# A change to a kernel

A Trainium2 kernel in raw Bass. Each change is traced through the code before it is run; then its result is given, and at the end why.

## The inputs

From the reference program:

~~~python
kernel_name = 'mk_conv_seq_d1_conv_nhwc512_08b3f2'
_drawn_inputs = setup_inputs
def setup_inputs(seed: int = 0):
    np.random.seed(seed)
    _w = jnp.asarray
    def _rec_inputs():
        import jax
        import jax.numpy as jnp
        _gk = jax.random.key(seed)
        x = 7.22e-05 + 1 * jax.random.normal(jax.random.fold_in(_gk, 1), (16, 32, 32, 512), jnp.float32)
        return x
    x = _rec_inputs()
    def _L0_conv_setup():
        import jax, jax.numpy as jnp
        import numpy as np
        CH = 512
        HEADS = 8
        HEAD_CH = 64
        HIDDEN = HEADS * HEAD_CH
        GROUPS = 32
        EPS = 1e-05
        def group_norm(x, scale, offset):
            b, h, w, c = x.shape
            xg = x.reshape(b, h, w, GROUPS, c // GROUPS)
            mean = jnp.mean(xg, axis=(1, 2, 4), keepdims=True)
            var = jnp.var(xg, axis=(1, 2, 4), keepdims=True)
            xg = (xg - mean) * jax.lax.rsqrt(var + EPS)
            return xg.reshape(b, h, w, c) * scale + offset
        key = jax.random.key(seed)
        ks = jax.random.split(key, 6)
        x = jax.random.normal(ks[0], (16, 32, 32, CH), dtype=jnp.float32)
        gn_scale = jnp.ones((CH,), dtype=jnp.float32)
        gn_offset = jnp.zeros((CH,), dtype=jnp.float32)
        w_qkv = jax.random.normal(ks[1], (CH, 3 * HIDDEN), dtype=jnp.float32) * 0.02
        w_out = jax.random.normal(ks[2], (HIDDEN, CH), dtype=jnp.float32) * 0.02
        b_out = jax.random.normal(ks[3], (CH,), dtype=jnp.float32) * 0.02
        return {'x': x, 'gn_scale': gn_scale, 'gn_offset': gn_offset, 'w_qkv': w_qkv, 'w_out': w_out, 'b_out': b_out}
    _L0_conv_all = _L0_conv_setup()
    _L0_conv_in = {k: v for k, v in _L0_conv_all.items() if k in ('gn_scale', 'gn_offset', 'w_qkv', 'w_out', 'b_out', )}
    del _L0_conv_all
    return {
        "x": x,
        "L0_conv_gn_scale": _L0_conv_in["gn_scale"],
        "L0_conv_gn_offset": _L0_conv_in["gn_offset"],
        "L0_conv_w_qkv": _L0_conv_in["w_qkv"],
        "L0_conv_w_out": _L0_conv_in["w_out"],
        "L0_conv_b_out": _L0_conv_in["b_out"],
    }
def setup_inputs(seed=0):
    import zlib
    import numpy as np
    out = dict(_drawn_inputs(seed))
    spreads = {'L0_conv_gn_scale': (1.0, 0.6), 'L0_conv_gn_offset': (0.0, 0.742)}
    factors = {'L0_conv_b_out': 3.014}
    for name, (base, spread) in spreads.items():
        noise = np.random.default_rng([zlib.crc32(name.encode()), seed]).standard_normal(out[name].shape)
        drawn = base * np.exp(spread * noise) if base else spread * noise
        out[name] = jnp.asarray(drawn.astype(out[name].dtype))
    for name, factor in factors.items():
        out[name] = (out[name] * factor).astype(out[name].dtype)
    return out
~~~

## The kernel

This version passes the check below. Parts that the changes do not touch are left out, as marked.

~~~python
import numpy as np
import concourse.bass as bass
from concourse import mybir
from contextlib import ExitStack
F32, F16, I32 = mybir.dt.float32, mybir.dt.float16, mybir.dt.int32
ACT = mybir.ActivationFunctionType
ALU = mybir.AluOpType
AX = mybir.AxisListType
P = 128
B, TOK, CH = 16, 1024, 512
HEADS, HD = 8, 64
GROUP = 16
EPS = 1e-5
CC = CH // P
TB = TOK // P
HALF = 512
VW = 130
LO = HD + 1
UNITS = 64
TOP = 2.0 ** 14
ROWC = 2.0 ** 15
SHIFT_UP = 8 * float(np.log(2.0))
EXPONENT = 0x7F800000
RSQRT_GUESS = float(0x5F3759DF)
NEWTON = 3
# ... lines 26 to 91 stand in the diff
def conv_attention(nc, x, gamma, beta, w_qkv, w_out, b_out, out):
    x_blocks = x.rearrange("b h w c -> (b h w) c").rearrange("(n p) c -> n p c", p=P)
    out_blocks = out.rearrange("b h w c -> (b h w) c").rearrange("(n p) c -> n p c", p=P)
    ctx = ExitStack()
    with ctx:
        def sb(name, shape, dt):
            return ctx.enter_context(nc.sbuf_tensor(name, shape, dt))
        def ps(name, shape, dt):
            return ctx.enter_context(nc.psum_tensor(name, shape, dt))
        def sem(name):
            return ctx.enter_context(nc.semaphore(name))
        ident32 = sb("ident32", [P, P], F32)
        ident16 = sb("ident16", [P, P], F16)
        group_mean = sb("group_mean", [P, P], F32)
# ... lines 106 to 108 left out
        wq = sb("wq", [P, 2, CC, 3 * CH], F16)
        wo = sb("wo", [P, 2, CC, CH], F16)
        red = sb("red", [P, 8], F32)
        top = sb("top", [P, 8], F32)
        pw = sb("pw", [P, 8], F32)
        sc = sb("sc", [P, 8], F32)
        inv = sb("inv", [P, 8], F32)
        tot = sb("tot", [P, 8], F32)
        cns = sb("cns", [P, 4], F32)
# ... lines 118 to 121 left out
        x_in = sb("x_in", [P, 2, CH], F32)
# ... lines 123 to 127 left out
        mv = sb("mv", [P, CC, 2], F32)
        gn = sb("gn", [P, 16, CC], F32)
        gmean, dev, dev2, vd, veps, half_v, three_halves, half_bits, root, a_c, ma_c, b_c, ah, bh, az, bz = (
            gn[:, i, :] for i in range(16))
        nt = sb("nt", [P, 2, CC], F32)
        xn = sb("xn", [P, 2, CC, TOK], F16)
        K1 = sb("K1", [P, 4, TOK], F16)
        K2 = sb("K2", [P, 4, TOK], F16)
        Q1 = sb("Q1", [P, 4, TOK], F16)
        Q2 = sb("Q2", [P, 4, TOK], F16)
        V = sb("V", [P, TB, 10, VW], F16)
        mx = sb("mx", [P, 2, TB, 2], F32)
        mx8 = sb("mx8", [P, TB], F32)
        ms = sb("ms", [P, 2, TB], F16)
# ... lines 142 to 147 left out
        O32 = sb("O32", [P, 2, TB, P], F32)
        OT = sb("OT", [P, 2, CC, TOK], F16)
        res = sb("res", [P, 4, CH], F32)
        w_stage = work[:, :].rearrange("p (c n) -> p c n", c=CC)
        wo_stage = P32[:, :, :].rearrange("p a b -> p (a b)").rearrange("p (c n) -> p c n", c=CC)
        w_abs = xn[:, :, :, :].rearrange("p a c n -> p (a c n)")[:, 0:CC * 3 * CH].rearrange(
# ... lines 154 to 160 stand in the diff
        const_ready = sem("const_ready")
        maxima_in = sem("maxima_in")
        maxima_out = sem("maxima_out")
        setup_step = sem("setup_step")
        bound_in = sem("bound_in")
        bound_out = sem("bound_out")
        setup_done = sem("setup_done")
        x_loaded = [sem(f"x_loaded{i}") for i in range(2)]
        res_loaded = [sem(f"res_loaded{i}") for i in range(4)]
        res_biased = sem("res_biased")
        stored = [sem(f"stored{i}") for i in range(4)]
# ... lines 172 to 177 stand in the diff
        dev_ready = sem("dev_ready")
        guess_ready = sem("guess_ready")
        newton_step = sem("newton_step")
        coef_ready = sem("coef_ready")
        silu_ready = sem("silu_ready")
        xn_f32 = sem("xn_f32")
        xn_hi = sem("xn_hi")
        xn_lo = sem("xn_lo")
        v_moved = sem("v_moved")
        mx8_ready = sem("mx8_ready")
        shift_ready = sem("shift_ready")
        scores_ready = sem("scores_ready")
        exp_done = sem("exp_done")
        lo_dve = sem("lo_dve")
        lo_pool = sem("lo_pool")
        pv_done = sem("pv_done")
        pv_lo_out = sem("pv_lo_out")
        pv_out = sem("pv_out")
        o_normed = sem("o_normed")
        block = ctx.enter_context(nc.Block())
        @block.sync
        def _(sp):
# ... lines 200 to 205 left out
            def load_x(image, t, filled):
                src = x_blocks[bass.ds(sp.snap(image * TB + t), 1)].rearrange("o p c -> p (o c)")
                wait(sp, side_filled, filled)
                sp.dma_start(x_in[:, t % 2, :], src).then_inc(x_loaded[t % 2], 16)
            def load_res(image, t):
                src = x_blocks[bass.ds(sp.snap(image * TB + t), 1)].rearrange("o p c -> p (o c)")
                wait(sp, stored[t % 4], 32 * image + 16 * (t // 4))
                sp.dma_start(res[:, t % 4, :], src).then_inc(res_loaded[t % 4], 16)
            def store(image, t, drained):
                dst = out_blocks[bass.ds(sp.snap(image * TB + t), 1)].rearrange("o p c -> p (o c)")
# ... lines 216 to 222 stand in the diff
                for u in range(16):
                    for use in side_uses(s, u, first, last):
# ... lines 225 to 240 stand in the diff
                for s in (1, 2, 3):
                    step(b, s, now)
                step(b + 1, 0, now)
            now = cnt.later(B - 1)
            for s in (1, 2, 3):
                step(B - 1, s, now, last=True)
# ... lines 247 to 253 stand in the diff
                sp.wait_ge(stored[t], 32 * B)
        @block.gpsimd
        def _(pool):
            nc.gpsimd.memset(ident32[:], 0.0).then_inc(const_ready, 1)
            nc.gpsimd.memset(group_mean[:], 1.0 / GROUP).then_inc(const_ready, 1)
# ... lines 259 to 286 left out
            def low_xn(image, c):
                pool.wait_ge(xn_hi, 4 * image + c + 1)
                nc.gpsimd.tensor_tensor(xn[:, 1, c, :], xT[:, c, :], xn[:, 0, c, :], ALU.subtract
                                        ).then_inc(xn_lo, 1)
            def add_bias(image, t):
                pool.wait_ge(res_loaded[t % 4], 32 * image + 16 * (t // 4) + 16)
                nc.gpsimd.tensor_tensor(res[:, t % 4, :], res[:, t % 4, :], bias[:], ALU.add
                                        ).then_inc(res_biased, 1)
            def low_probs(b, v):
                pool.wait_ge(exp_done, UNITS * b + v + 1)
                wait(pool, pv_done, UNITS * b + v - 3)
                nc.gpsimd.tensor_tensor(Pl[:, v % 4, :], P32[:, v % 2, :], Ph[:, v % 4, :], ALU.subtract
                                        ).then_inc(lo_pool, 1)
            def normalise(b, half):
                pool.wait_ge(pv_out, 16 * b + half + 1)
                pair, hh, q = half // 4 % 4, half // 2 % 2, half % 2
# ... lines 303 to 305 left out
            def step(b, s, first=False, last=False):
                for u in range(16):
                    v = 16 * s + u
                    if v % 2 == 0 and not (first and v == 0):
# ... lines 310 to 321 stand in the diff
            for c in range(CC):
                low_xn(0, c)
            step(0, 0, first=True)
            with pool.Fori(0, B - 1) as b:
# ... lines 326 to 331 left out
            normalise(B - 1, 15)
            for t in range(4, 8):
                add_bias(B - 1, t)
        @block.scalar
# ... lines 336 to 360 stand in the diff
                act.wait_ge(coef_ready, image + 1)
                wait(act, xn_f32, 4 * image + c)
                nc.scalar.activation(z, xT[:, c, :], ACT.Identity, scale=az[:, c:c + 1], bias=bz[:, c:c + 1])
                nc.scalar.activation(th, xT[:, c, :], ACT.Tanh, scale=ah[:, c:c + 1], bias=bh[:, c:c + 1]
                                     ).then_inc(silu_ready, 1)
            def exponentials(b, v):
                act.wait_ge(scores_ready, UNITS * b + v + 1)
                if v % 2 == 0:
                    wait(act, lo_dve, 32 * b + v // 2)
                else:
                    wait(act, lo_pool, 32 * b + v // 2)
                nc.scalar.activation(P32[:, v % 2, :], ST[:, v % 2, :], ACT.Exp, scale=cns[:, 0:1])
                wait(act, pv_done, UNITS * b + v - 3)
                nc.scalar.activation(Ph[:, v % 4, :], ST[:, v % 2, :], ACT.Exp, scale=cns[:, 0:1]
                                     ).then_inc(exp_done, 1)
            def low_sums(b, half):
                act.wait_ge(pv_done, UNITS * b + 4 * half + 4)
                wait(act, pv_out, 16 * b + half - 1)
                nc.scalar.activation(pv_lo[:, half % 2].rearrange("p (a q) d -> p a q d", a=2),
                                     pv_blocks[:, :, :, LO:LO + HD], ACT.Copy).then_inc(pv_lo_out, 1)
# ... lines 381 to 393 stand in the diff
                if use[0] == "var":
                    for c in range(CC):
                        silu_parts(0, c)
            step(0, 0, cnt, first=True)
            with act.Fori(0, B - 1) as b:
                now = cnt.later(b)
# ... lines 400 to 402 left out
            now = cnt.later(B - 1)
# ... lines 404 to 409 left out
        def _(dve):
# ... lines 411 to 436 left out
            nc.vector.tensor_reduce(red[:, 2:3], bound[:], AX.X, ALU.max).then_inc(maxima_in, 1)
# ... lines 438 to 447 left out
            nc.vector.tensor_scalar(bound16[:], bound[:], sc[:, 2:3], None, ALU.mult).then_inc(bound_in, 1)
# ... lines 449 to 451 left out
            scale_of(sc[:, 3:6], inv[:, 3:6], top[:, 3:6])
            then(nc.vector.tensor_scalar(tot[:, 0:3], inv[:, 3:6], inv[:, 0:1], inv[:, 2:3], ALU.mult, ALU.mult))
            then(nc.vector.tensor_scalar(cns[:, 0:1], tot[:, 0:1], tot[:, 1:2], HD ** -0.5, ALU.mult, ALU.mult))
            then(nc.vector.tensor_scalar(cns[:, 1:2], tot[:, 2:3], inv[:, 1:2], None, ALU.mult))
# ... lines 456 to 522 stand in the diff
                    dve.wait_ge(dve_step, n + 2)
# ... lines 524 to 532 stand in the diff
                    dve.wait_ge(dve_step, n + 1)
# ... lines 534 to 541 stand in the diff
                    stats.then_inc(bn_done, 1)
            def aggregate(image):
                for c in range(CC):
                    aggr = nc.vector.bn_aggr(mv[:, c, :], st[:, c, :])
                aggr.then_inc(chan_stats, 1)
                dve.wait_ge(chan_stats, image + 1)
            def coefficients(image):
                n = DVE_STEPS * image + 3
                dve.wait_ge(newton_step, 4 * NEWTON * (image + 1))
                nc.vector.tensor_tensor(a_c, gam[:], root, ALU.mult).then_inc(dve_step, 1)
                dve.wait_ge(dve_step, n + 1)
                nc.vector.tensor_tensor(ma_c, gmean, a_c, ALU.mult).then_inc(dve_step, 1)
                dve.wait_ge(dve_step, n + 2)
                nc.vector.tensor_tensor(b_c, bet[:], ma_c, ALU.subtract).then_inc(dve_step, 1)
                dve.wait_ge(dve_step, n + 3)
                nc.vector.tensor_scalar(ah, a_c, 0.5, None, ALU.mult)
                nc.vector.tensor_scalar(bh, b_c, 0.5, None, ALU.mult).then_inc(dve_step, 1)
# ... lines 559 to 561 left out
            def silu(image, c):
                dve.wait_ge(silu_ready, CC * image + c + 1)
                nc.vector.scalar_tensor_tensor(out=xT[:, c, :], in0=th, scalar=1.0, in1=z,
                                               op0=ALU.add, op1=ALU.mult).then_inc(xn_f32, 1)
                dve.wait_ge(xn_f32, CC * image + c + 1)
                nc.vector.tensor_copy(xn[:, 0, c, :], xT[:, c, :]).then_inc(xn_hi, 1)
            def low_probs(b, v):
                dve.wait_ge(exp_done, UNITS * b + v + 1)
                wait(dve, pv_done, UNITS * b + v - 3)
                nc.vector.tensor_tensor(Pl[:, v % 4, :], P32[:, v % 2, :], Ph[:, v % 4, :], ALU.subtract
                                        ).then_inc(lo_dve, 1)
            def sums(b, half):
                dve.wait_ge(pv_lo_out, 16 * b + half + 1)
                wait(dve, o_normed, 16 * b + half - 1)
                nc.vector.reciprocal(den[:, half % 2, :].rearrange("p (a q) -> p a q", a=2),
                                     pv_blocks[:, :, :, HD])
                nc.vector.tensor_tensor(pv_sum[:, half % 2].rearrange("p (a q) d -> p a q d", a=2),
                                        pv_blocks[:, :, :, 0:HD],
                                        pv_lo[:, half % 2].rearrange("p (a q) d -> p a q d", a=2), ALU.add
# ... lines 581 to 595 stand in the diff
                        move_v(b, cnt)
                    if s == 2 and not last:
# ... lines 598 to 612 stand in the diff
                    dve.wait_ge(bn_done, 1)
                    aggregate(0)
                if use[0] == "var":
# ... lines 616 to 621 stand in the diff
                for s in (1, 2, 3):
                    step(b, s, now)
                step(b + 1, 0, now)
            now = cnt.later(B - 1)
            for s in (1, 2, 3):
# ... lines 627 to 633 stand in the diff
            for i in range(3):
                for c in range(CC):
                    last_mm = nc.tensor.matmul(bound_psum[:, i, :], bound16[:, c:c + 1].to_broadcast([P, P]),
                                               w_abs[:, c, i * CH:(i + 1) * CH], start=(c == 0),
# ... lines 638 to 713 stand in the diff
                    pe.wait_ge(exp_done, UNITS * b + v + 1)
                    if v % 2 == 0:
                        pe.wait_ge(lo_dve, 32 * b + v // 2 + 1)
                    else:
                        pe.wait_ge(lo_pool, 32 * b + v // 2 + 1)
                    if kp == 0:
                        wait(pe, pv_out, 16 * b + v // 4)
                    if v == 0:
                        pe.wait_ge(side_drained, cnt.mark["v"])
                    if v == 48:
                        pe.wait_ge(v_moved, b + 1)
                kb = 2 * kp + i
                for qb in range(4):
                    at = i * HALF + qb * P
# ... lines 728 to 731 left out
                    ins = nc.tensor.matmul(pv_blocks[:, qb // 2, qb % 2, 0:LO], Pl[:, v % 4, at:at + P],
                                           V[:, kb, v_slot(head), 0:LO], start=False, stop=end,
                                           skip_group_check=True)
                if i == 1:
                    ins.then_inc(pv_done, 1)
# ... lines 737 to 758 stand in the diff
                for s in (1, 2, 3):
                    step(b, s, now)
                step(b + 1, 0, now)
            now = cnt.later(B - 1)
# ... lines 763 to 770 left out
def kernel(**inputs):
# ... lines 772 to 775 left out
    for name in _INS:
        a = np.ascontiguousarray(inputs[name])
        arrays[f"in_{name}"] = a
        args.append(nc.dram_tensor(f"in_{name}", a.shape, mybir.dt.from_np(a.dtype), kind="ExternalInput").ap())
    args.append(nc.dram_tensor("out_0", (B, 32, 32, CH), F32, kind="ExternalOutput").ap())
    conv_attention(nc, *args)
    return run(nc, [arrays], core_ids=[0]).results[0]["out_0"]
~~~

## The check

Each version is built for the chip and then run in the instruction-level simulator with its race detector on. The run must end, and the outputs must be finite and agree with the reference within bounds. A version can fail by a data race, a semaphore race, a deadlock, NaN or inf, wrong values, a read of memory that it has not written, or a refusal by the build. The simulator fills memory that was never written with NaN and refuses most reads of bytes that still belong to an earlier tile.

## Change 1, to the kernel above

~~~diff
--- before.py
+++ after.py
@@ -26,66 +26,74 @@
 NORMED_MAX = float(GROUP * TOK) ** 0.5
 Q_SCALE, K_SCALE, V_SCALE = 3, 4, 5
 DVE_STEPS = 7
-MAX_PER_W = [3, 3, 3, 3, 2, 2, 0, 0]
+MAX_PER_W = [3, 2, 3, 2, 3, 2, 1, 0]
 def head_slot(pair, hh):
     return (pair % 2) * 2 + hh
 def rows_of(hh):
     return slice(hh * HD, hh * HD + HD)
 def v_slot(head):
     return head + 2 if head < 6 else head - 6
-def side_uses(step, u, first=False, last=False):
-    uses = []
+def top_uses(step, u, last=False):
     w, hh = u % 8, u // 8
     nxt = (step, 1) if hh == 0 else ((step + 1) % 4, 0)
-    if not (last and step == 3 and hh == 1):
-        done = sum(MAX_PER_W[:w])
-        for i in range(done, done + MAX_PER_W[w]):
-            uses.append(("max", *nxt, i // 2, i % 2))
-        if w == 6:
-            uses += [("shift", *nxt, 0), ("shift", *nxt, 1)]
-    if hh == 0 and w % 2 == 0 and not (last and step == 3):
-        uses.append(("qk", (step + 1) % 4, "qk"[w // 2 % 2], w // 4))
-    if u == 3 and not (first and step == 0):
-        uses += [("ot", (step - 1) % 4, 0), ("ot", (step - 1) % 4, 1)]
+    if last and step == 3 and hh == 1:
+        return []
+    if w == 7:
+        return [("shift", *nxt, 0), ("shift", *nxt, 1)]
+    done = sum(MAX_PER_W[:w])
+    return [("max", *nxt, i // 2, i % 2) for i in range(done, done + MAX_PER_W[w])]
+def side_uses(step, u, first=False, last=False):
+    if u in (0, 2, 4, 6) and not (last and step == 3):
+        return [("qk", (step + 1) % 4, "qk"[u // 2 % 2], u // 4)]
+    if u in (3, 5) and not (first and step == 0):
+        return [("ot", (step - 1) % 4, u // 4)]
     if step == 0 and u >= 8 and not first:
-        uses.append(("out", u - 8))
+        return [("out", u - 8)]
     if step == 1 and u >= 8 and not last:
-        uses.append(("xt", u - 8))
-    if step == 2 and u in (5, 6) and not last:
-        uses.append(("mean",) if u == 5 else ("var",))
+        return [("xt", u - 8)]
+    if step == 2 and u in (7, 8) and not last:
+        return [("mean",) if u == 7 else ("var",)]
     if step == 3 and u >= 8 and not last:
-        uses.append(("v", u - 8))
-    return uses
+        return [("v", u - 8)]
+    return []
+def side_before(step, u, first=False, last=False):
+    if u > 0:
+        return side_uses(step, u - 1, first, last)
+    return side_uses(step - 1, 15, last=last) if step > 1 else [] if first or step == 1 else side_uses(3, 15)
 def image_of(use, b, step):
     if use[0] in ("xt", "mean", "var", "v") or (use[0] == "qk" and step == 3):
         return b + 1
     if use[0] == "out" or (use[0] == "ot" and step == 0):
         return b - 1
     return b
+def image_before(use, b, step, u):
+    return image_of(use, b, step) if u > 0 else image_of(use, b, step - 1) if step > 0 else b
 PROLOGUE = ([("xt", t) for t in range(TB)] + [("mean",), ("var",)]
-            + [("qk", 0, "qk"[i % 2], i // 2) for i in range(4)] + [("v", t) for t in range(TB)]
-            + [("max", 0, 0, i // 2, i % 2) for i in range(16)] + [("shift", 0, 0, 0), ("shift", 0, 0, 1)])
+            + [("qk", 0, "qk"[i % 2], i // 2) for i in range(4)] + [("v", t) for t in range(TB)])
+TOP_PROLOGUE = [("max", 0, 0, i // 2, i % 2) for i in range(16)] + [("shift", 0, 0, 0), ("shift", 0, 0, 1)]
 EPILOGUE = [("ot", 3, 0), ("ot", 3, 1)] + [("out", t) for t in range(TB)]
 IMAGE_USES = [x for s in range(4) for u in range(16) for x in side_uses(s, u)]
-WITH_HI = ("qk", "v", "ot")
+HI_PARTS = {"qk": 2, "v": 1, "ot": 1}
 class Count:
-    PER_IMAGE = {"use": len(IMAGE_USES), "hi": sum(x[0] in WITH_HI for x in IMAGE_USES)}
-    def __init__(self, use=0, hi=0, heads=0, marks=None, bank=0):
-        self.use, self.hi, self.heads, self.bank = use, hi, heads, bank
-        self.mark = dict(marks or {"qk": 0, "shift": 0, "v": 0, "ot": 0})
+    PER_IMAGE = {"side": len(IMAGE_USES), "hi": sum(HI_PARTS.get(x[0], 0) for x in IMAGE_USES),
+                 "top": HEADS * 18, "heads": HEADS}
+    def __init__(self, side=0, hi=0, top=0, heads=0, mark=None):
+        self.side, self.hi, self.top, self.heads = side, hi, top, heads
+        self.mark = dict(mark or {"qk": 0, "v": 0, "ot": 0})
     def passed(self, use):
-        self.use = self.use + 1
-        self.bank = 1 - self.bank
-        if use[0] in WITH_HI:
-            self.hi = self.hi + 1
+        if use[0] in ("max", "shift"):
+            self.top = self.top + 1
+            if use[0] == "shift" and use[3] == 1:
+                self.heads = self.heads + 1
+            return
+        self.side = self.side + 1
+        self.hi = self.hi + HI_PARTS.get(use[0], 0)
         if use[0] in self.mark:
-            self.mark[use[0]] = self.use
-        if use[0] == "shift" and use[3] == 1:
-            self.heads = self.heads + 1
+            self.mark[use[0]] = self.side
     def later(self, images):
-        n = images * self.PER_IMAGE["use"]
-        return Count(self.use + n, self.hi + images * self.PER_IMAGE["hi"], self.heads + images * HEADS,
-                     {kind: at + n for kind, at in self.mark.items()}, self.bank)
+        n = {name: images * per for name, per in self.PER_IMAGE.items()}
+        return Count(self.side + n["side"], self.hi + n["hi"], self.top + n["top"], self.heads + n["heads"],
+                     {kind: at + n["side"] for kind, at in self.mark.items()})
 def wait(eng, sem, count):
     if not isinstance(count, int) or count > 0:
         eng.wait_ge(sem, count)
@@ -154,7 +162,8 @@
             "p (c n) -> p c n", c=CC)
         ST = ps("ST", [P, 2, 2 * HALF], F32)
         PV = ps("PV", [P, 2, 512], F32)
-        SD = ps("SD", [P, 2, 512], F32)
+        SD = ps("SD", [P, 512], F32)
+        TP = ps("TP", [P, 512], F32)
         bound_psum = ST[:, :, :].rearrange("p a (b n) -> p (a b) n", n=512)
         pv_blocks = PV[:, :, 0:2 * (LO + HD)].rearrange("p a (q c) -> p a q c", q=2)
         w_loaded = sem("w_loaded")
@@ -172,6 +181,8 @@
         side_filled = sem("side_filled")
         side_hi = sem("side_hi")
         side_drained = sem("side_drained")
+        top_filled = sem("top_filled")
+        top_drained = sem("top_drained")
         bn_done = sem("bn_done")
         chan_stats = sem("chan_stats")
         dve_step = sem("dve_step")
@@ -216,7 +227,7 @@
                 wait(sp, side_drained, drained)
                 sp.dma_start(dst, res[:, t % 4, :]).then_inc(stored[t % 4], 16)
             def step(b, s, cnt, first=False, last=False):
-                filled = [cnt.use, cnt.use]
+                filled = [cnt.side, cnt.side]
                 if s == 1:
                     for t in range(4):
                         load_res(b, t)
@@ -225,16 +236,16 @@
                         cnt.passed(use)
                         if use[0] == "xt":
                             load_x(b + 1, use[1], filled[use[1]])
-                            filled.append(cnt.use)
+                            filled.append(cnt.side)
                         if use[0] == "out":
-                            store(b - 1, use[1], cnt.use)
+                            store(b - 1, use[1], cnt.side)
                             if use[1] < 4:
                                 load_res(b - 1, use[1] + 4)
             cnt = Count()
             for use in PROLOGUE:
                 cnt.passed(use)
                 if use[0] == "xt":
-                    load_x(0, use[1], cnt.use - 2)
+                    load_x(0, use[1], use[1] - 1)
             step(0, 0, cnt, first=True)
             with sp.Fori(0, B - 1) as b:
                 now = cnt.later(b)
@@ -247,7 +258,7 @@
             for use in EPILOGUE:
                 now.passed(use)
                 if use[0] == "out":
-                    store(B - 1, use[1], now.use)
+                    store(B - 1, use[1], now.side)
                     if use[1] < 4:
                         load_res(B - 1, use[1] + 4)
             for t in range(4):
@@ -310,12 +321,12 @@
                         low_probs(b, v - 1)
                     if v % 4 == 1 and not (first and v == 1):
                         normalise(b, v // 4 - 1)
-                    if s == 2 and u == 6 and not last:
+                    if s == 2 and u == 9 and not last:
                         newton(b + 1)
-                    if s == 2 and 9 <= u < 13 and not last:
-                        low_xn(b + 1, u - 9)
-                    if s == 2 and u >= 12:
-                        add_bias(b, u - 12)
+                    if s == 2 and u >= 12 and not last:
+                        low_xn(b + 1, u - 12)
+                    if s == 3 and u < 4:
+                        add_bias(b, u)
                     if s == 0 and 11 <= u < 15 and not first:
                         add_bias(b - 1, u - 7)
             newton(0)
@@ -336,25 +347,23 @@
         def _(act):
             act.wait_ge(setup_done, 1)
             def side(use, image, cnt):
-                bank = cnt.bank
-                if use[0] in WITH_HI:
-                    act.wait_ge(side_filled, cnt.use + 1)
+                if use[0] in HI_PARTS:
+                    act.wait_ge(side_filled, cnt.side + 1)
                 if use[0] == "qk":
                     _, pair, which, half = use
                     dst, col = (Q1, Q_SCALE) if which == "q" else (K1, K_SCALE)
                     for hh in range(2):
                         r = rows_of(hh)
-                        hi = nc.scalar.activation(dst[r, head_slot(pair, hh), bass.ts(half, HALF)],
-                                                  SD[r, bank, :], ACT.Identity, scale=sc[r, col:col + 1])
-                    hi.then_inc(side_hi, 1)
+                        nc.scalar.activation(dst[r, head_slot(pair, hh), bass.ts(half, HALF)], SD[r, :],
+                                             ACT.Identity, scale=sc[r, col:col + 1]).then_inc(side_hi, 1)
                 if use[0] == "v":
                     wait(act, v_moved, image)
                     nc.scalar.activation(V[:, use[1], 2:10, 0:HD],
-                                         SD[:, bank, :].rearrange("p (h d) -> p h d", d=HD), ACT.Identity,
+                                         SD[:].rearrange("p (h d) -> p h d", d=HD), ACT.Identity,
                                          scale=sc[:, V_SCALE:V_SCALE + 1]).then_inc(side_hi, 1)
                 if use[0] == "ot":
                     _, pair, half = use
-                    nc.scalar.activation(OT[:, 0, pair, bass.ts(half, HALF)], SD[:, bank, :], ACT.Copy
+                    nc.scalar.activation(OT[:, 0, pair, bass.ts(half, HALF)], SD[:], ACT.Copy
                                          ).then_inc(side_hi, 1)
                 cnt.passed(use)
             def silu_parts(image, c):
@@ -381,13 +390,16 @@
             def step(b, s, cnt, first=False, last=False):
                 for u in range(16):
                     v = 16 * s + u
+                    for use in side_before(s, u, first, last):
+                        side(use, image_before(use, b, s, u), cnt)
                     exponentials(b, v)
                     if v % 4 == 1 and not (first and v == 1):
                         low_sums(b, v // 4 - 1)
-                    for use in side_uses(s, u, first, last):
-                        side(use, image_of(use, b, s), cnt)
-                    if s == 2 and 8 <= u < 12 and not last:
-                        silu_parts(b + 1, u - 8)
+                    if s == 2 and 11 <= u < 15 and not last:
+                        silu_parts(b + 1, u - 11)
+                    if s == 0 and u == 15:
+                        for use in side_uses(s, u, first, last):
+                            side(use, image_of(use, b, s), cnt)
             cnt = Count()
             for use in PROLOGUE:
                 side(use, 0, cnt)
@@ -456,67 +468,55 @@
             then(nc.vector.reciprocal(cns[:, 2:3], cns[:, 0:1]))
             nc.vector.tensor_scalar(cns[:, 3:4], cns[:, 2:3], SHIFT_UP, None, ALU.mult).then_inc(setup_done, 1)
             dve.wait_ge(setup_done, 1)
-            def side(use, b, image, cnt):
-                kind, bank = use[0], cnt.bank
-                if kind == "shift" and use[3] == 0:
-                    dve.wait_ge(side_drained, cnt.use)
-                    nc.vector.tensor_reduce(mx8[:], mx[:, use[2]], AX.X, ALU.max).then_inc(mx8_ready, 1)
-                    dve.wait_ge(mx8_ready, cnt.heads + 1)
-                    nc.vector.tensor_scalar(ms[:, use[2], :], mx8[:], cns[:, 3:4], -1.0 / (HD * ROWC),
-                                            ALU.subtract, ALU.mult).then_inc(shift_ready, 1)
-                dve.wait_ge(side_filled, cnt.use + 1)
-                if kind in WITH_HI:
+            def side(use, image, cnt):
+                kind = use[0]
+                dve.wait_ge(side_filled, cnt.side + 1)
+                if kind in HI_PARTS:
                     dve.wait_ge(side_hi, cnt.hi + 1)
-                if kind == "max":
-                    _, pair, hh, qb, kh = use
-                    nc.vector.reduce_max(mx[:, hh, qb, kh:kh + 1], SD[:, bank, :], AX.X).then_inc(side_drained, 1)
-                if kind == "shift":
-                    _, pair, hh, half = use
-                    r = rows_of(1 - hh)
-                    nc.vector.tensor_copy(Q2[r, head_slot(pair, hh), bass.ts(half, HALF)], SD[r, bank, :]
-                                          ).then_inc(side_drained, 1)
                 if kind == "qk":
                     _, pair, which, half = use
                     cols = bass.ts(half, HALF)
                     for hh in range(2):
                         r, other, slot = rows_of(hh), rows_of(1 - hh), head_slot(pair, hh)
+                        hi, lo, col = ((Q1[r, slot, cols], Q2[r, slot, cols], Q_SCALE) if which == "q" else
+                                       (K1[r, slot, cols], K1[other, slot, cols], K_SCALE))
+                        if hh == 1:
+                            dve.wait_ge(side_hi, cnt.hi + 2)
+                        low = nc.vector.scalar_tensor_tensor(out=lo, in0=SD[r, :], scalar=sc[r, col:col + 1],
+                                                             in1=hi, op0=ALU.mult, op1=ALU.subtract)
+                    low.then_inc(side_drained, 1)
+                    for hh in range(2):
+                        r, other, slot = rows_of(hh), rows_of(1 - hh), head_slot(pair, hh)
                         if which == "q":
                             nc.vector.tensor_copy(Q1[other, slot, cols], Q1[r, slot, cols])
-                            low = nc.vector.scalar_tensor_tensor(
-                                out=Q2[r, slot, cols], in0=SD[r, bank, :], scalar=sc[r, Q_SCALE:Q_SCALE + 1],
-                                in1=Q1[r, slot, cols], op0=ALU.mult, op1=ALU.subtract)
                         else:
                             nc.vector.tensor_copy(K2[r, slot, cols], K1[r, slot, cols])
-                            low = nc.vector.scalar_tensor_tensor(
-                                out=K1[other, slot, cols], in0=SD[r, bank, :], scalar=sc[r, K_SCALE:K_SCALE + 1],
-                                in1=K1[r, slot, cols], op0=ALU.mult, op1=ALU.subtract)
-                    low.then_inc(side_drained, 1)
                 if kind == "v":
                     wait(dve, v_moved, image)
                     nc.vector.scalar_tensor_tensor(
-                        out=V[:, use[1], 2:10, LO:LO + HD], in0=SD[:, bank, :].rearrange("p (h d) -> p h d", d=HD),
+                        out=V[:, use[1], 2:10, LO:LO + HD], in0=SD[:].rearrange("p (h d) -> p h d", d=HD),
                         scalar=sc[:, V_SCALE:V_SCALE + 1], in1=V[:, use[1], 2:10, 0:HD],
                         op0=ALU.mult, op1=ALU.subtract).then_inc(side_drained, 1)
                 if kind == "ot":
                     _, pair, half = use
                     cols = bass.ts(half, HALF)
-                    nc.vector.tensor_tensor(OT[:, 1, pair, cols], SD[:, bank, :], OT[:, 0, pair, cols],
+                    nc.vector.tensor_tensor(OT[:, 1, pair, cols], SD[:], OT[:, 0, pair, cols],
                                             ALU.subtract).then_inc(side_drained, 1)
                 if kind == "out":
                     dve.wait_ge(res_biased, TB * image + use[1] + 1)
-                    nc.vector.scalar_tensor_tensor(out=res[:, use[1] % 4, :], in0=SD[:, bank, :],
+                    nc.vector.scalar_tensor_tensor(out=res[:, use[1] % 4, :], in0=SD[:],
                                                    scalar=cns[:, 1:2], in1=res[:, use[1] % 4, :],
                                                    op0=ALU.mult, op1=ALU.add).then_inc(side_drained, 1)
                 if kind == "xt":
                     wait(dve, xn_lo, CC * image)
                     wait(dve, xn_hi, CC * image)
                     nc.vector.tensor_copy(xT[:, :, bass.ts(use[1], P)],
-                                          SD[:, bank, :].rearrange("p (c n) -> p c n", c=CC)
+                                          SD[:].rearrange("p (c n) -> p c n", c=CC)
                                           ).then_inc(side_drained, 1)
                 if kind == "mean":
                     n = DVE_STEPS * image
-                    nc.vector.tensor_copy(gmean, SD[:, bank, 0:CC]).then_inc(side_drained, 1)
-                    dve.wait_ge(side_drained, cnt.use + 1)
+                    nc.vector.tensor_copy(gmean, SD[:, 0:CC]).then_inc(side_drained, 1)
+                    dve.wait_ge(side_drained, cnt.side + 1)
                     nc.vector.tensor_tensor(dev, mv[:, :, 0], gmean, ALU.subtract).then_inc(dve_step, 1)
                     dve.wait_ge(dve_step, n + 1)
                     nc.vector.tensor_tensor(dev2, dev, dev, ALU.mult).then_inc(dve_step, 1)
@@ -524,9 +524,9 @@
                     nc.vector.tensor_tensor(vd, dev2, mv[:, :, 1], ALU.add).then_inc(dev_ready, 1)
                 if kind == "var":
                     n = DVE_STEPS * image + 2
-                    nc.vector.tensor_scalar(veps, SD[:, bank, 0:CC], EPS, None, ALU.add
+                    nc.vector.tensor_scalar(veps, SD[:, 0:CC], EPS, None, ALU.add
                                             ).then_inc(side_drained, 1)
-                    dve.wait_ge(side_drained, cnt.use + 1)
+                    dve.wait_ge(side_drained, cnt.side + 1)
                     nc.vector.tensor_scalar(half_v, veps, 0.5, None, ALU.mult)
                     nc.vector.tensor_scalar(half_bits.bitcast(I32), veps.bitcast(I32), 1, None,
                                             ALU.logical_shift_right).then_inc(dve_step, 1)
@@ -534,8 +534,27 @@
                     nc.vector.tensor_scalar(root.bitcast(I32), half_bits.bitcast(I32), -1.0, RSQRT_GUESS,
                                             ALU.mult, ALU.add).then_inc(guess_ready, 1)
                 cnt.passed(use)
+            def shifts(hh, cnt):
+                dve.wait_ge(top_drained, cnt.top)
+                nc.vector.tensor_reduce(mx8[:], mx[:, hh], AX.X, ALU.max).then_inc(mx8_ready, 1)
+                dve.wait_ge(mx8_ready, cnt.heads + 1)
+                nc.vector.tensor_scalar(ms[:, hh, :], mx8[:], cns[:, 3:4], -1.0 / (HD * ROWC),
+                                        ALU.subtract, ALU.mult).then_inc(shift_ready, 1)
+            def top_use(use, cnt):
+                dve.wait_ge(top_filled, cnt.top + 1)
+                if use[0] == "max":
+                    _, pair, hh, qb, kh = use
+                    nc.vector.reduce_max(mx[:, hh, qb, kh:kh + 1], TP[:], AX.X).then_inc(top_drained, 1)
+                else:
+                    _, pair, hh, half = use
+                    r = rows_of(1 - hh)
+                    nc.vector.tensor_copy(Q2[r, head_slot(pair, hh), bass.ts(half, HALF)], TP[r, :]
+                                          ).then_inc(top_drained, 1)
+                cnt.passed(use)
+                if use[0] == "max" and use[3:] == (TB - 1, 1):
+                    shifts(use[2], cnt)
             def channel_stats(image, i, cnt):
-                dve.wait_ge(side_drained, cnt.use)
+                dve.wait_ge(side_drained, cnt.side)
                 c, half = i // 2, i % 2
                 stats = nc.vector.bn_stats(st[:, c, 6 * half:6 * half + 6], xT[:, c, bass.ts(half, HALF)])
                 if i == 7:
@@ -581,15 +600,23 @@
                                         ).then_inc(pv_out, 1)
             def move_v(b, cnt):
                 wait(dve, pv_done, UNITS * b)
-                dve.wait_ge(side_drained, cnt.use)
+                dve.wait_ge(side_drained, cnt.side)
                 nc.vector.tensor_copy(V[:, :, 0:2, :], V[:, :, 8:10, :]).then_inc(v_moved, 1)
             def step(b, s, cnt, first=False, last=False):
                 for u in range(16):
                     v = 16 * s + u
+                    for use in side_before(s, u, first, last):
+                        side(use, image_before(use, b, s, u), cnt)
+                    tops = top_uses(s, u, last)
+                    for use in tops[0:1]:
+                        top_use(use, cnt)
                     if v % 2 == 1:
                         low_probs(b, v - 1)
-                    for use in side_uses(s, u, first, last):
-                        side(use, b, image_of(use, b, s), cnt)
+                    for use in tops[1:]:
+                        top_use(use, cnt)
+                    if s == 0 and u == 15:
+                        for use in side_uses(s, u, first, last):
+                            side(use, image_of(use, b, s), cnt)
                     if v % 4 == 1 and not (first and v == 1):
                         sums(b, v // 4 - 1)
                     if s == 0 and u == 7:
@@ -598,15 +625,15 @@
                         if u < 4:
                             channel_stats(b + 1, 2 * u, cnt)
                             channel_stats(b + 1, 2 * u + 1, cnt)
-                        if u == 4:
+                        if u == 5:
                             aggregate(b + 1)
-                        if u == 7:
+                        if u == 10:
                             coefficients(b + 1)
-                        if 9 <= u < 13:
-                            silu(b + 1, u - 9)
+                        if u >= 12:
+                            silu(b + 1, u - 12)
             cnt = Count()
             for use in PROLOGUE:
-                side(use, 0, 0, cnt)
+                side(use, 0, cnt)
                 if use == ("xt", TB - 1):
                     for i in range(8):
                         channel_stats(0, i, cnt)
@@ -616,6 +643,8 @@
                     coefficients(0)
                     for c in range(CC):
                         silu(0, c)
+            for use in TOP_PROLOGUE:
+                top_use(use, cnt)
             step(0, 0, cnt, first=True)
             with dve.Fori(0, B - 1) as b:
                 now = cnt.later(b)
@@ -627,7 +656,7 @@
                 step(B - 1, s, now, last=True)
             sums(B - 1, 15)
             for use in EPILOGUE:
-                side(use, B - 1, B - 1, now)
+                side(use, B - 1, now)
         @block.tensor
         def _(pe):
             pe.wait_ge(bound_in, 1)
@@ -638,76 +667,86 @@
                                                stop=(c == CC - 1))
             last_mm.then_inc(bound_out, 1)
             pe.wait_ge(setup_done, 1)
-            def three_passes(bank, stationary, moving):
-                for c in range(CC):
-                    for i, j in ((0, 0), (0, 1), (1, 0)):
-                        ins = nc.tensor.matmul(SD[:, bank, :], stationary(i, c), moving(j, c),
-                                               start=(c == 0 and i + j == 0), stop=(c == CC - 1 and i == 1))
+            SPLIT = ("qk", "v", "out")
+            PASSES = [(c, i, j) for c in range(CC) for i, j in ((0, 0), (0, 1), (1, 0))]
+            def three_passes(stationary, moving, part):
+                for c, i, j in PASSES if part is None else PASSES[:6] if part == 0 else PASSES[6:]:
+                    ins = nc.tensor.matmul(SD[:], stationary(i, c), moving(j, c),
+                                           start=(c == 0 and i + j == 0), stop=(c == CC - 1 and i == 1))
                 return ins
-            def side(use, image, cnt):
-                kind, bank = use[0], cnt.bank
-                wait(pe, side_drained, cnt.use - 1)
-                if kind == "max":
+            def top_use(use, cnt):
+                wait(pe, top_drained, cnt.top)
+                if use[0] == "max":
                     _, pair, hh, qb, kh = use
                     r, slot = rows_of(hh), head_slot(pair, hh)
                     if qb == kh == 0:
                         wait(pe, side_drained, cnt.mark["qk"])
-                    ins = nc.tensor.matmul(SD[:, bank, :], Q1[r, slot, bass.ts(qb, P)],
-                                           K1[r, slot, bass.ts(kh, HALF)], start=True, stop=True)
-                if kind == "shift":
+                    ins = nc.tensor.matmul(TP[:], Q1[r, slot, bass.ts(qb, P)], K1[r, slot, bass.ts(kh, HALF)],
+                                           start=True, stop=True)
+                else:
                     _, pair, hh, half = use
                     pe.wait_ge(shift_ready, cnt.heads + 1)
                     for i in range(4):
                         qb = 4 * half + i
-                        ins = nc.tensor.matmul(SD[:, bank, bass.ts(i, P)],
-                                               ms[:, hh, qb:qb + 1].to_broadcast([P, P]), ident16[:],
-                                               start=True, stop=True)
+                        ins = nc.tensor.matmul(TP[:, bass.ts(i, P)], ms[:, hh, qb:qb + 1].to_broadcast([P, P]),
+                                               ident16[:], start=True, stop=True)
+                ins.then_inc(top_filled, 1)
+                cnt.passed(use)
+            def side(use, image, cnt, part=None):
+                kind = use[0]
+                if part != 1:
+                    wait(pe, side_drained, cnt.side)
                 if kind == "qk":
                     _, pair, which, half = use
                     col = pair * P + (0 if which == "q" else CH)
-                    pe.wait_ge(xn_lo, CC * (image + 1))
-                    ins = three_passes(bank, lambda i, c: wq[:, i, c, col:col + P],
-                                       lambda j, c: xn[:, j, c, bass.ts(half, HALF)])
+                    if part != 1:
+                        pe.wait_ge(xn_lo, CC * (image + 1))
+                    ins = three_passes(lambda i, c: wq[:, i, c, col:col + P],
+                                       lambda j, c: xn[:, j, c, bass.ts(half, HALF)], part)
                 if kind == "v":
-                    ins = three_passes(bank, lambda i, c: xn[:, i, c, bass.ts(use[1], P)],
-                                       lambda j, c: wq[:, j, c, 2 * CH:3 * CH])
+                    ins = three_passes(lambda i, c: xn[:, i, c, bass.ts(use[1], P)],
+                                       lambda j, c: wq[:, j, c, 2 * CH:3 * CH], part)
+                if kind == "out":
+                    if part != 1:
+                        pe.wait_ge(side_drained, cnt.mark["ot"])
+                    ins = three_passes(lambda i, c: OT[:, i, c, bass.ts(use[1], P)],
+                                       lambda j, c: wo[:, j, c, :], part)
+                if part == 0:
+                    return
                 if kind == "ot":
                     _, pair, half = use
                     pe.wait_ge(o_normed, 16 * image + 4 * (pair + 1))
                     for i in range(4):
-                        ins = nc.tensor.transpose(SD[:, bank, bass.ts(i, P)], O32[:, pair % 2, 4 * half + i, :],
+                        ins = nc.tensor.transpose(SD[:, bass.ts(i, P)], O32[:, pair % 2, 4 * half + i, :],
                                                   ident32[:])
-                if kind == "out":
-                    pe.wait_ge(side_drained, cnt.mark["ot"])
-                    ins = three_passes(bank, lambda i, c: OT[:, i, c, bass.ts(use[1], P)],
-                                       lambda j, c: wo[:, j, c, :])
                 if kind == "xt":
                     t = use[1]
                     pe.wait_ge(x_loaded[t % 2], 16 * (TB // 2 * image + t // 2 + 1))
                     for c in range(CC):
-                        ins = nc.tensor.transpose(SD[:, bank, bass.ts(c, P)], x_in[:, t % 2, bass.ts(c, P)],
+                        ins = nc.tensor.transpose(SD[:, bass.ts(c, P)], x_in[:, t % 2, bass.ts(c, P)],
                                                   ident32[:])
                 if kind == "mean":
                     pe.wait_ge(chan_stats, image + 1)
-                    ins = nc.tensor.matmul(SD[:, bank, 0:CC], group_mean[:], mv[:, :, 0], start=True, stop=True)
+                    ins = nc.tensor.matmul(SD[:, 0:CC], group_mean[:], mv[:, :, 0], start=True, stop=True)
                 if kind == "var":
                     pe.wait_ge(dev_ready, image + 1)
-                    ins = nc.tensor.matmul(SD[:, bank, 0:CC], group_mean[:], vd, start=True, stop=True)
+                    ins = nc.tensor.matmul(SD[:, 0:CC], group_mean[:], vd, start=True, stop=True)
                 ins.then_inc(side_filled, 1)
                 cnt.passed(use)
-            def scores(b, v, cnt):
+            def scores(b, v, i, cnt):
                 head, q, kp = v // 8, v // 4 % 2, v % 4
                 slot = head_slot(head // 2, head % 2)
-                if v % 8 == 0:
-                    pe.wait_ge(side_drained, cnt.mark["shift"])
-                wait(pe, exp_done, UNITS * b + v - 1)
-                for i in range(2):
-                    kb = bass.ts(2 * kp + i, P)
-                    dst = ST[:, v % 2, bass.ts(i, HALF)]
-                    nc.tensor.matmul(dst, K1[:, slot, kb], Q1[:, slot, bass.ts(q, HALF)], start=True, stop=False)
-                    ins = nc.tensor.matmul(dst, K2[:, slot, kb], Q2[:, slot, bass.ts(q, HALF)], start=False,
-                                           stop=True)
-                ins.then_inc(scores_ready, 1)
+                if i == 0:
+                    if v % 8 == 0:
+                        pe.wait_ge(top_drained, cnt.top)
+                    wait(pe, exp_done, UNITS * b + v - 1)
+                kb = bass.ts(2 * kp + i, P)
+                dst = ST[:, v % 2, bass.ts(i, HALF)]
+                nc.tensor.matmul(dst, K1[:, slot, kb], Q1[:, slot, bass.ts(q, HALF)], start=True, stop=False)
+                ins = nc.tensor.matmul(dst, K2[:, slot, kb], Q2[:, slot, bass.ts(q, HALF)], start=False,
+                                       stop=True)
+                if i == 1:
+                    ins.then_inc(scores_ready, 1)
             def times_v(b, v, i, cnt):
                 head, kp = v // 8, v % 4
                 if i == 0:
@@ -737,22 +776,29 @@
             def step(b, s, cnt, first=False, last=False):
                 for u in range(16):
                     v = 16 * s + u
-                    uses = side_uses(s, u, first, last)
-                    scores(b, v, cnt)
-                    for use in uses[0:1]:
-                        side(use, image_of(use, b, s), cnt)
+                    sides, tops = side_uses(s, u, first, last), top_uses(s, u, last)
+                    before = (b, v - 2) if v >= 2 else (b - 1, UNITS + v - 2)
+                    scores(b, v, 0, cnt)
+                    scores(b, v, 1, cnt)
+                    for use in tops[0:1]:
+                        top_use(use, cnt)
                     if not (first and v < 2):
-                        before = (b, v - 2) if v >= 2 else (b - 1, UNITS + v - 2)
                         times_v(*before, 0, cnt)
-                    for use in uses[1:2]:
-                        side(use, image_of(use, b, s), cnt)
-                    if not (first and v < 2):
                         times_v(*before, 1, cnt)
-                    for use in uses[2:]:
-                        side(use, image_of(use, b, s), cnt)
+                    for use in sides:
+                        if use[0] in SPLIT:
+                            side(use, image_of(use, b, s), cnt, part=0)
+                    for use in tops[1:2]:
+                        top_use(use, cnt)
+                    for use in sides:
+                        side(use, image_of(use, b, s), cnt, part=1 if use[0] in SPLIT else None)
+                    for use in tops[2:]:
+                        top_use(use, cnt)
             cnt = Count()
             for use in PROLOGUE:
                 side(use, 0, cnt)
+            for use in TOP_PROLOGUE:
+                top_use(use, cnt)
             step(0, 0, cnt, first=True)
             with pe.Fori(0, B - 1) as b:
                 now = cnt.later(b)
~~~

### Trace

1. The hunks, in order.
 - Schedule tables: `MAX_PER_W`, new `top_uses`, one-use `side_uses`, `side_before`, `image_before`, `TOP_PROLOGUE`, `HI_PARTS`, and `Count` with side/hi/top/heads.
 - PSUM: `SD` becomes [P,512] and `TP` [P,512] is new. Semaphores `top_filled` and `top_drained` are new.
 - SP: counts come from `cnt.side`; the prologue `load_x` threshold is `use[1] - 1`.
 - Pool: `newton` at u=9, `low_xn` at u>=12, `add_bias` at step 3, u<4.
 - ACT: qk increments `side_hi` twice; sides are taken one unit late; silu parts run at u=11..14.
 - DVE: `side` lags, the low parts precede the copies, `shifts` and `top_use` are new, aggregate is at u=5, coefficients at 10, silu from 12.
 - PE: `three_passes` is split in two parts, and `TP` uses are interleaved.

2. PSUM space. `ST` is 2×1024×4 = 8192 bytes, 4 banks. `PV` is 4096 bytes, 2 banks. `SD` and `TP` are 2048 bytes each. The sum is 8 banks, exactly what PSUM has, and unchanged from the old two-bank `SD`.

3. Are the counts consistent? `MAX_PER_W` gives 3+2+3+2+3+2+1+0 = 16, so i=15, which is (qb,kh)=(7,1), comes at w=6 and the two shifts at w=7. Per head that is 18, per image 144 = `HEADS * 18`. Sides per image: qk 16, ot 8, out 8, xt 8, mean and var 2, v 8, total 50. Hi parts: 32+8+8 = 48. The loop body runs steps 1, 2, 3 and the next step 0, which is one full set, so `cnt.later(b)` matches. `u // 4` for ot gives 0 at u=3 and 1 at u=5; for qk it gives 0,0,1,1. These agree.

4. Does the lagging consumer take each side once and in PE order? For u>0, ACT and DVE take `side_uses(step, u - 1)`. Step 0 u=15 is consumed at once by `if s == 0 and u == 15`, and step 1 u=0 returns []. Step 2 u=0 takes xt 7 with image b+1 through `image_of(use, b, step - 1)`. Step 0 u=0 takes v 7 of `side_uses(3, 15)` with image b, already the new image there. In the last image, step 3 u=15 has no side. Nothing is skipped or doubled.

5. Is `SD` overwritten too early, now that it is single? PE does `wait(pe, side_drained, cnt.side)` before part 0, so every earlier side is drained. For qk the increment hangs on `low` of hh=1, after DVE waited `cnt.hi + 2`; ACT has therefore finished both halves too. For v and ot DVE waits `cnt.hi + 1`. Part 1 skips the wait, but it continues the same group. That closes the overwrite.

6. Do ACT and DVE collide on the bank of `SD`? After `cnt.hi + 1` DVE reads `SD[0:64]` while ACT may read `SD[64:128]`. The Trainium skill's PSUM page states that accesses to different 32-partition quadrants of one bank run clean. DVE touches rows 64 on only after `dve.wait_ge(side_hi, cnt.hi + 2)`. No shared quadrant.

7. Does interleaving spoil accumulation? Part 0 is `PASSES[:6]`, with start at c=0, i=j=0; then one `TP` matmul with start=True; then `PASSES[6:]` with stop at c=3, i=1. The skill's PSUM page limits what a first matmul clears to its own bank, and `TP` is another bank. The sum survives. All `side` uses write only `SD`.

8. The copies `Q1[other, slot]` and `K2[r, slot]` now follow the `side_drained` increment and carry none. Who reads them? Max reads only `Q1[r]` and `K1[r]`, the ACT-written rows, so the `mark["qk"]` wait is enough. Scores read all rows, after `pe.wait_ge(top_drained, cnt.top)` at v%8==0. Head 0 of pair s+1: its last qk is at PE u=6, DVE takes it at u=7, and its tops run at u=8..15, later on the in-order DVE queue. The wait at the next v%8==0 covers the copies. In the prologue `TOP_PROLOGUE` follows all qk. For write-after-read, the slot's previous scores belong to pair s-1, issued before the qk matmuls whose `side_filled` DVE waited on.

9. The `TP` handshake. PE waits `top_drained` = `cnt.top`, writes, increments `top_filled`; DVE waits `cnt.top + 1`, reads, increments `top_drained`. First: 0, then 1. After head 0 both are 18. `shifts` runs after `passed`, waits `top_drained` 16, then `mx8_ready` heads+1 before writing `ms`; PE waits `shift_ready` heads+1. `ms[:, hh]` had its previous readers finished, since DVE consumed those shifts. One engine increments each semaphore.

10. Deadlock at unit v. PE runs scores(v), top 0, times_v(v-2), part 0, top 1, part 1, top 2. DVE runs side(u-1), top 0, low_probs(v-1) if odd, other tops, sums. Side u-1 was filled in PE's previous unit, and ACT makes its hi before exp(v). Top 1 needs top 0 drained, which DVE reaches without PE's later work. Low_probs needs exp(v-1), whose scores are older. Sums at v%4==1 needs ACT `low_sums`, thus pv of unit v-2, issued before top 1. times_v with kp=0 at v%4==2 needs `pv_out` from DVE's unit v-1. No cycle. Step 0 u=15: PE fills `out` after the two shifts, and DVE takes it after both.

11. The image pipeline in step 2. Xt 7 is drained at DVE u=0, stats run at u=0..3, aggregate at 5, PE mean at 7, var at 8, DVE var at 9, pool newton at 9, coefficients at 10, ACT silu 0 at 11, DVE silu 0 at 12. ACT silu 1 at 12 waits `xn_f32` of DVE's silu 0 at 12, which needs only ACT's u=11. At u=13 ACT does `low_sums` before silu, so DVE's sums finishes. Pool's `low_xn` 3 at u=15 feeds the qk of step 3 u=0. Closed.

12. `bn_aggr` reads `st` on the same engine without a `bn_done` wait in the loop. The skill's vector page warns that such a read needs a semaphore. At u=4 three tops run: top 1's `top_filled` follows PE's wait on top 0's drain, which DVE issued after the last `bn_stats`. DVE's wait thus orders it by u=5.

13. Overwrites of `xn` at u>=12 come after qk of pair 3 (u<=6) was drained. `V` is rewritten at step 3 u>=8, after unit 47's matmuls at u=1. `x_in` for t waits on xt t-2: prologue threshold t-1, loop `filled[t]`. `res_biased`: t=0..3 at step 3, then 4..7 at u=11..14, against DVE's `out` 4 at u=13 and 7 at u=15; the reload of slot 0 needs only `out` 0, drained at u=9. All close. The ACT and PE epilogue lines are partly left out; the new signatures still accept the old argument form for `side`.

14. Forecast: no fault met. The riskiest new access is the scores' read of the unsignalled copies to `Q1[other]` and `K2`, closed by `pe.wait_ge(top_drained, cnt.top)`; second is the two-engine read of `SD`, closed by `cnt.hi + 2`. The version should pass.

Verdict before the run: it passes the check (chance of passing: 86 in 100).

### Result

The version passed the check.

## Why change 1 passed

A near version deadlocked:

~~~text
DeadlockException: Deadlock detected!
simulate(): machine quiescent with 22 timeline(s) still parked — deadlock:
  core 0 I-387: parked on SemWait { wait: SyncWait { sync_type: semaphore, id: 144, ant_name: Some("pv_out"), wait_mode: sem_ge_reg, wait_value: None, wait_reg: Some("Pool_tmp_384") }, receive_overhead_ns: 35 }
  core 0 I-5160: parked on SemWait { wait: SyncWait { sync_type: semaphore, id: 123, ant_name: Some("top_drained"), wait_mode: sem_ge_reg, wait_value: None, wait_reg: Some("PE_tmp_5157") }, receive_overhead_ns: 29 }
[cut]
~~~

From that version to this one:

~~~diff
--- before.py
+++ after.py
@@ -60,5 +60,5 @@
     if u > 0:
         return side_uses(step, u - 1, first, last)
-    return side_uses(step - 1, 15, first, last) if step > 0 else [] if first else side_uses(3, 15)
+    return side_uses(step - 1, 15, last=last) if step > 1 else [] if first or step == 1 else side_uses(3, 15)
 def image_of(use, b, step):
     if use[0] in ("xt", "mean", "var", "v") or (use[0] == "qk" and step == 3):
@@ -398,4 +398,7 @@
                     if s == 2 and 11 <= u < 15 and not last:
                         silu_parts(b + 1, u - 11)
+                    if s == 0 and u == 15:
+                        for use in side_uses(s, u, first, last):
+                            side(use, image_of(use, b, s), cnt)
             cnt = Count()
             for use in PROLOGUE:
@@ -612,4 +615,7 @@
                     for use in tops[1:]:
                         top_use(use, cnt)
+                    if s == 0 and u == 15:
+                        for use in side_uses(s, u, first, last):
+                            side(use, image_of(use, b, s), cnt)
                     if v % 4 == 1 and not (first and v == 1):
                         sums(b, v // 4 - 1)
~~~

The easiest place to break is the last side of step 0 of an image. The consumers lag PE by one unit, and the next unit lies in `step(b, 1, now)`. The loop body emits that step once for every `b`, without `first`. PE's own `step(0, 0, cnt, first=True)` issues no `("out", 7)`.

In the near version `side_before` at step 1, u=0 returned `side_uses(step - 1, 15, first, last)`, so on the trip b=0 DVE expected an `out` that PE never issued. By the printed code, 22 prologue sides plus 4 qk make 26, so DVE waits for `side_filled` 27. PE's 27th fill is the qk of step 1, u=0, and the second top stands between its two parts. That top waits for `top_drained` 55 (18 + 36 + 1), which DVE would raise only after the side. This fits the message's PE wait on `top_drained`. Pool's wait on `pv_out` is likely the follow-on, since DVE never reaches the `sums` of step 1, u=1. DVE's own entry is cut.

Here `if first or step == 1` returns [] at that place, and the two `if s == 0 and u == 15:` blocks take `out` 7 inside step 0, where `first` is known. The rule comes from the code: each consumer must take exactly the sides PE issues.

The trace in hindsight. The forecast was right. Step 4 decided it, with "Step 0 u=15 is consumed at once" and "step 1 u=0 returns []". It did not run the image where step 0 has `first=True`, which is the reason for those lines; there both PE and the consumers get [] at u=15.

Step 7 is false in "then one `TP` matmul with start=True". At u=15 of steps 0 and 3 the top between the parts of `out` 7 or `v` 7 is the second shift, which issues four matmuls. They stay in `TP`'s bank, so the finding holds.

The pass settles the simulator's view of steps 8, 12 and 13. Step 13 said that some epilogue lines are left out. Chip behaviour is not run.

To carry over. When consumers are made to lag the producer by one unit, check the units at the seam between a peeled first step and the loop body: the body is emitted once, so a lagged use whose existence depends on `first` must not be taken there on every trip; here it is taken before the seam.
